# A change to a kernel

A Trainium2 kernel in raw Bass. Each change is traced through the code before it is run; then its result is given, and at the end why.

## The inputs

From the reference program:

~~~python
kernel_name = 'mk_xattn_ffn_d1_seqx_r8_42ee46'
~~~

The reference program's inputs, by name, type and shape:

~~~text
x: float32 [16, 100, 256]
ctx_2048: float32 [16, 1444, 256]
L0_xattn_Wq: float32 [256, 256]
L0_xattn_bq: float32 [256]
L0_xattn_Wkv: float32 [256, 512]
L0_xattn_bkv: float32 [512]
L0_xattn_Wp: float32 [256, 256]
L0_xattn_bp: float32 [256]
L0_ffn_Wr: float32 [256, 8]
L0_ffn_br: float32 [8]
L0_ffn_W1: float32 [256, 1024]
L0_ffn_b1: float32 [1024]
L0_ffn_W2: float32 [1024, 256]
L0_ffn_b2: float32 [256]
L0_ffn_A1: float32 [8, 16, 256]
L0_ffn_B1: float32 [8, 1024, 16]
L0_ffn_A2: float32 [8, 16, 1024]
L0_ffn_B2: float32 [8, 256, 16]
~~~

## The kernel

This version passes the check below. Parts that the changes do not touch are left out, as marked.

~~~python
from contextlib import ExitStack
import concourse.bass as bass
import numpy as np
from concourse import mybir
F32 = mybir.dt.float32
BF16 = mybir.dt.bfloat16
F16 = mybir.dt.float16
ALU = mybir.AluOpType
ACT = mybir.ActivationFunctionType
AX = mybir.AxisListType
RMAX = bass.bass_isa.ReduceOp.max
ds = bass.ds
P = 128
BATCH, SEQ, D = 16, 100, 256
H, HD = 16, 16
NQ = BATCH * SEQ
NK = 16 * 1444
E, R, FF = 8, 16, 1024
DC = D // P
FC = FF // P
LORA_SCALE = 2.0
EPS = 1e-5
QMAX = 127.0
PMAX = 255.0
SMIN = 1e-8
RNE = 12582912.0
HALF_RANGE = 1024.0
QT_TILES = 13
NQP = QT_TILES * P
XTILES = 16
TPS = 4
STEP = TPS * P
Q_STEPS = XTILES // TPS
K_STEPS = NK // STEP
STEPS = Q_STEPS + K_STEPS + 1
RING = 3
LOOP_AT = Q_STEPS + 1
LOOP_N = (STEPS - 1 - RING - LOOP_AT) // RING
BODIES = 12
CHUNKS = 2 * BODIES
CSTEP = 962
CSIZE = NK - (CHUNKS - 1) * CSTEP
CHALF = CSIZE // 2
JOBS = 2 * QT_TILES
BLOCKS, BODY_C = 4, 3
QB = NQ // BLOCKS
GROUPS, GT = 15, 4
BTILES = GROUPS * GT
TILES = BODY_C * BTILES + 1
LASTK = NK - P
DUP = BODY_C * BTILES * P - LASTK
YR = 5
LAG_SUM, LAG_PV = 2, 3
SINGLE = (2, 6, 10, 14)
JOBS_AT = [1 if s in SINGLE else 2 for s in range(GROUPS)]
SHARED = [g for g in range(GROUPS) if g + 2 not in SINGLE]
REGION = BTILES * P
REGIONS = [(0, REGION), (REGION, REGION), (2 * REGION, NK - 2 * REGION)]
KROWS = ((0, 0), (16, 0), (32, 0), (48, 1), (64, 1), (80, 2))
QROWS = ((0, 0), (16, 1), (32, 2), (48, 0), (64, 1), (80, 0))
NROW = 6 * HD
MROW = NROW + 3
ACT_TILES, POOL_TILES = slice(2, 3), slice(3, 4)
VCH = 20
VPARTS = GROUPS // 5
SLOTS_BLOCK = BODY_C * JOBS + 2
SLOTS_HEAD = BLOCKS * SLOTS_BLOCK + 2
assert sum(JOBS_AT) == JOBS and CSIZE % 2 == 0 and DUP == 64
assert Q_STEPS + 1 + RING * LOOP_N <= STEPS - 2
EPI_SLOT = 6
ITEMS = FC * E
BATCH_I = 8
AR, CR = 4, 16
R_STEPS = 8 + 2 * 9 + 1
class Step:
    def __init__(self, first, i=None):
        self.first, self.i = first, i
        self.n = first if i is None else first + RING * i
        self.r = first % RING
    def uses(self, since):
        u = (self.first - since) // RING + 1
        return u if self.i is None else u + self.i
    def __add__(self, k):
        return Step(self.first + k, self.i)
def prep_slots(eng, slot):
    for k in range(-1, LOOP_AT):
        slot(Step(k))
    with eng.Fori(0, LOOP_N) as i:
        for s in range(RING):
            slot(Step(LOOP_AT + s, i))
    for k in range(LOOP_AT + RING * LOOP_N, STEPS + 1):
        slot(Step(k))
def has(k, first=0):
    return k.i is not None or first <= k.first < STEPS
def build(nc, x, ctx, Wq, bq, Wkv, bkv, Wp, bp, Wr, br, W1, b1, W2, b2, A1, B1, A2, B2, out):
    stack = ExitStack()
    with stack:
        def sem(name):
            return stack.enter_context(nc.semaphore(name))
        def dram(name, shape, dt):
            return nc.dram_tensor(name, shape, dt, kind="Internal").ap()
        def tensors(st):
            return lambda name, shape, dt: st.enter_context(nc.sbuf_tensor(name, shape, dt))
        kT_d = dram("kT_parts", (3, D, NK), BF16)
        qT_d = dram("qT_parts", (3, D, XTILES * P), BF16)
        v32_d = dram("v_float", (TILES * P, D), F32)
        v_d = dram("v_int", (H * 9, P, VCH * HD), BF16)
        vx_d = dram("v_int_last", (H, P, HD), BF16)
        x_rows, ctx_rows = x.rearrange("b s d -> (b s) d"), ctx.rearrange("b s d -> (b s) d")
        psum = stack.enter_context(nc.psum_tensor("psum", [P, 8, 512], F32))
        sb = tensors(stack)
        identf = sb("identf", [P, P], F32)
        identb = sb("identb", [P, P], BF16)
        ones = sb("ones", [P, 1], F32)
        ones_x = sb("ones_x", [P, 1], F32)
        sel = sb("sel", [P, HD + 1], F32)
        vabs = sb("vabs", [P, D], F32)
        vscale = sb("vscale", [P, D], F32)
        vinv = sb("vinv", [P, D], F32)
        vmax = sb("vmax", [P, D], F32)
        O = sb("O", [SEQ, BLOCKS * H + 1, BLOCKS, HD], F32)
        with ExitStack() as st:
            sb = tensors(st)
            src = sb("src", [P, RING, TPS, D], F32)
            srcT = sb("srcT", [P, RING, DC, STEP], F32)
            kv = sb("kv", [P, RING, TPS, 2 * D], F32)
            kq = sb("kq", [P, RING, TPS * H, HD], F32)
            kscale = sb("kscale", [P, RING, TPS * H], F32)
# ... lines 129 to 137 left out
            xsq = sb("xsq", [P, QT_TILES, D], F32)
            stat = sb("stat", [P, 3, QT_TILES], F32)
        with ExitStack() as st:
            sb = tensors(st)
            K3 = sb("K3", [P, 2, NK], BF16)
            QT = sb("QT", [P, 3, NQP], BF16)
            mpart = sb("mpart", [P, QT_TILES, CHUNKS], F32)
            mx = sb("mx", [P, 3, QT_TILES], F32)
            m3 = sb("m3", [P, 3, QT_TILES], BF16)
            mT = sb("mT", [3 * QT_TILES, P], BF16)
            vwin = sb("vwin", [P, VPARTS, VCH, HD], BF16)
            vxw = sb("vxw", [P, HD], BF16)
            pv_s = sb("pv_s", [P, QB], F32)
# ... lines 151 to 212 left out
        src_turned, src_copied = sem("src_turned"), sem("src_copied")
        projected, biased = sem("projected"), sem("biased")
        abs_done, scale_done, inv_done, scaled, rounded_k, kprime = (
            sem("abs_done"), sem("scale_done"), sem("inv_done"), sem("scaled"), sem("rounded_k"), sem("kprime"))
        k_turned, part0, rest0, part1, part2 = sem("k_turned"), sem("part0"), sem("rest0"), sem("part1"), sem("part2")
        v_step_max, v_max = sem("v_step_max"), sem("v_max")
        k_stored = [sem(f"k_stored{r}") for r in range(RING)]
        v_stored = [sem(f"v_stored{r}") for r in range(RING)]
        v_absmax, v_scaled = sem("v_absmax"), sem("v_scaled")
        vin_in, vin_scaled, vo_ready, vo_stored = sem("vin_in"), sem("vin_scaled"), sem("vo_ready"), sem("vo_stored")
        vx_in, vx_scaled, vx_round, vx_zero, vx_stored = sem("vx_in"), sem("vx_scaled"), sem("vx_round"), sem("vx_zero"), sem("vx_stored")
        k_in = [sem(f"k_in{r}") for r in range(3)]
        q_in, m_in = sem("q_in"), sem("m_in")
        v_in = [sem(f"v_in{q}") for q in range(VPARTS)]
        vxw_in = sem("vxw_in")
        main_init, ones_ready, ring_init = sem("main_init"), sem("ones_ready"), sem("ring_init")
        s1_ready, s1_free = sem("s1_ready"), sem("s1_free")
        m_step, m3_ready, mt_copied = sem("m_step"), sem("m3_ready"), sem("mt_copied")
# ... lines 231 to 247 left out
        def wait_prep_stores(eng):
            for r in range(RING):
                last = Step(STEPS - 1 - (STEPS - 1 - r) % RING)
                eng.wait_ge(k_stored[r], 48 * last.uses(r))
                eng.wait_ge(v_stored[r], 16 * last.uses(Q_STEPS + (r - Q_STEPS) % RING))
        def kv_psum(j):
            return psum[:, 2 + j, :]
        ct_psum, kt_psum = psum[:, 0:2, :], psum[:, 6:8, :]
        def s1_buf(n):
            return psum[:, 2 * (n % 2):2 * (n % 2) + 2, :]
        def s2_bank(j):
            return psum[:, 4 + j % 2, 0:QB]
        PV, SUM = psum[:, 6, 0:QB], psum[:, 7, 0:QB]
        def block_of(h, b):
            return BLOCKS * h + b
        def groups_before(h, b, c):
            return BODY_C * GROUPS * block_of(h, b) + GROUPS * c
        def tiles_before(h, b, c):
            return TILES * block_of(h, b) + 1 + BTILES * c
        def body_of(h, b, c):
            return BODIES * h + BODY_C * b + c
        PRO_SLOTS = BODIES * JOBS + 2
        def s1_at(h, b, c, pass1):
            if pass1:
                return PRO_SLOTS + SLOTS_HEAD * h + SLOTS_BLOCK * b + JOBS * c
            return PRO_SLOTS + SLOTS_HEAD * (H - 1) + 2 * b
        def bodies(eng, body, head_start=lambda h, pass1: None):
            with eng.Fori(0, H - 1) as h:
                head_start(h, True)
                with eng.Fori(0, BLOCKS) as b:
                    body(h, b, 0, True)
                    with eng.Fori(1, BODY_C) as c:
                        body(h, b, c, True, later=True)
                body(h, None, None, True)
            head_start(H - 1, False)
            with eng.Fori(0, BLOCKS) as b:
                body(H - 1, b, 0, False)
                with eng.Fori(1, BODY_C) as c:
                    body(H - 1, b, c, False, later=True)
        FW = 16 * (10 + E + E * DC)
        T2 = psum[:, 4:6, 0:QB]
        def item(i):
            pair, e, f2 = i // (2 * E), i % (2 * E) // 2, i % 2
            return 2 * pair + f2, e, 2 * (pair % 2) + f2
# ... lines 292 to 398 left out
            def then(ins):
                nonlocal n
                n += 1
                ins.then_inc(r_step, 1)
                dve.wait_ge(r_step, n)
            def per_row(v):
                return v.unsqueeze(2).to_broadcast([SEQ, BATCH, E])
# ... lines 406 to 516 left out
            def t2_batch(b, k):
                pe.wait_ge(c_made, AR + ITEMS * b + BATCH_I * (k + 1))
                if k == 0:
                    pe.wait_ge(t2_copied, b)
                for f2 in range(2):
                    for g in range(4):
                        i = BATCH_I * k + 2 * g + f2
                        f, e, _ = item(i)
                        last = pe.matmul(psum[32 * g:32 * g + R, 4 + e // 4, 0:QB], a2T[:, f, e * R:(e + 1) * R],
                                         act_c[:, i % CR, :], start=(f == 0), stop=(f == FC - 1), skip_group_check=True)
                last.then_inc(t2_done_c, 1)
# ... lines 528 to 569 left out
        def _(sp):
# ... lines 571 to 577 left out
            def key_row(k):
                if k.i is None and k.first == STEPS - 1:
                    return NK - STEP
                return (k.n - Q_STEPS) * STEP
            def load(k):
                if not has(k, Q_STEPS):
                    return
                if k.i is not None or k.first >= Q_STEPS + RING:
                    sp.wait_ge(src_turned, k.n - RING + 1)
                sp.dma_start(src[:, k.r, :, :], ctx_rows[ds(key_row(k), STEP), :].rearrange("(t p) d -> p t d", p=P))\
                    .then_inc(src_in[k.r], 16)
            def store_v(k):
                if not has(k, Q_STEPS):
                    return
                sp.wait_ge(biased, TPS * (k.n + 1))
                if k.i is None and k.first == STEPS - 1:
                    sp.dma_start(v32_d[(TILES - 1) * P:TILES * P, :], kv[:, k.r, TPS - 1, D:2 * D])\
                        .then_inc(v_stored[k.r], 16)
                else:
                    sp.dma_start(v32_d[ds(key_row(k), STEP), :].rearrange("(t p) d -> p t d", p=P),
                                 kv[:, k.r, :, D:2 * D]).then_inc(v_stored[k.r], 16)
            def store_k(k):
                if not has(k):
                    return
                for i, made in enumerate((part0, part1, part2)):
                    sp.wait_ge(made, k.n + 1)
                    sp.sem_inc(sp_passed, 1)
                    new = 0
                    if k.i is None and k.first < Q_STEPS:
                        dst = qT_d[i, :, k.first * STEP:(k.first + 1) * STEP]
                    elif k.i is None and k.first == STEPS - 1:
                        new = STEP - NK % STEP
                        dst = kT_d[i, :, NK - STEP + new:NK]
                    else:
                        dst = kT_d[i, :, ds(key_row(k), STEP)]
                    sp.dma_start(dst.rearrange("(c p) n -> p c n", p=P), part[i][:, k.r, :, new:STEP])\
                        .then_inc(k_stored[k.r], 16)
            def slot(k):
                load(k + RING)
                store_v(k)
                store_k(k + -1)
            prep_slots(sp, slot)
            wait_prep_stores(sp)
            sp.wait_ge(k_turned, STEPS)
            sp.wait_ge(v_max, STEPS - Q_STEPS)
            def load_region(head, parity, r):
                at, size = REGIONS[r]
                for row, i in KROWS:
                    sp.dma_start(K3[row:row + HD, parity, at:at + size],
                                 kT_d[i, ds(head * HD, HD), at:at + size]).then_inc(k_in[r], 16)
            def load_q(head, ring):
                for row, i in QROWS:
                    sp.dma_start(QT[row:row + HD, ring, :], qT_d[i, ds(head * HD, HD), 0:NQP]).then_inc(q_in, 16)
            load_q(0, 0)
            for r in range(3):
                load_region(0, 0, r)
            sp.wait_ge(q_in, 96)
            load_q(1, 1)
            for r in range(3):
                sp.wait_ge(k_in[r], 96)
                load_region(1, 1, r)
            with sp.Fori(0, 9) as c:
                sp.wait_ge(vo_ready, c)
                sp.dma_start(vin[:], v32_d[ds(c * VCH * P, VCH * P), :].rearrange("(t p) d -> p t d", p=P))\
                    .then_inc(vin_in, 16)
                sp.wait_ge(vo_ready, c + 1)
                sp.dma_start(v_d.rearrange("(h c) p n -> c p h n", c=9)[ds(c, 1), :, :, :].rearrange("c p h n -> (c p) h n"),
                             vo[:].rearrange("p h t d -> p h (t d)")).then_inc(vo_stored, 16)
            sp.dma_start(vinx[:], v32_d[(TILES - 1) * P:TILES * P, :]).then_inc(vx_in, 16)
            sp.wait_ge(vx_zero, 1)
            sp.dma_start(vx_d.rearrange("h p d -> p h d"), vox[:]).then_inc(vx_stored, 16)
            sp.wait_ge(vx_stored, 16)
            sp.wait_ge(vo_stored, 16 * 9)
            for q in range(VPARTS):
                sp.dma_start(vwin[:, q, :, :].rearrange("p t d -> p (t d)"), v_d[q, :, :]).then_inc(v_in[q], 16)
            sp.dma_start(vxw[:], vx_d[0, :, :]).then_inc(vxw_in, 16)
            def next_values(h, b, c, last):
                carry = 0 if last else (BODY_C * b + c + 1) // BODIES
                for q in range(VPARTS):
                    sp.wait_ge(pv_done, YR + groups_before(h, b, c) + 5 * (q + 1))
                    sp.dma_start(vwin[:, q, :, :].rearrange("p t d -> p (t d)"),
                                 v_d[ds((h + carry) * 9 + 3 * ((c + 1) % BODY_C) + q, 1), :, :]
                                 .rearrange("a p n -> (a p) n")).then_inc(v_in[q], 16)
            def blocks(h, b, last, refill):
                head = (h if last else h + (b + 1) // BLOCKS)
                for c in range(BODY_C):
                    next_values(h, b, c, last)
                    if c == 0:
                        sp.wait_ge(pv_done_x, block_of(h, b) + 1)
                        sp.dma_start(vxw[:], vx_d[ds(head, 1), :, :].rearrange("a p n -> (a p) n"))\
                            .then_inc(vxw_in, 16)
                    if refill:
                        nxt = (h + 2) % H
                        load_region(nxt, h % 2, c)
            with sp.Fori(0, H - 1) as h:
                sp.wait_ge(q_in, 96 * (h + 2))
                load_q((h + 2) % H, (h + 2) % 3)
                with sp.Fori(0, BLOCKS - 1) as b:
                    blocks(h, b, False, False)
                blocks(h, BLOCKS - 1, False, True)
            with sp.Fori(0, BLOCKS) as b:
                blocks(H - 1, b, True, False)
            sp.wait_ge(s1_free, 2 + s1_at(H - 1, BLOCKS, 0, False) + 2)
            sp.dma_start(x1[:], x.rearrange("b s d -> s b d")).then_inc(x1_in, 16)
            sp.dma_start(wp[:], Wp.rearrange("(c p) n -> p c n", p=P)).then_inc(fw_in, 16)
            sp.dma_start(bp_r[:], bp.partition_broadcast(SEQ)).then_inc(fw_in, 16)
            sp.dma_start(wr[:], Wr.rearrange("(c p) n -> p c n", p=P)).then_inc(fw_in, 16)
            sp.dma_start(br_r[:], br.partition_broadcast(SEQ)).then_inc(fw_in, 16)
            sp.dma_start(w1[:], W1.rearrange("(c p) n -> p c n", p=P)).then_inc(fw_in, 16)
# ... lines 687 to 697 left out
            with sp.Fori(0, BLOCKS) as b:
                sp.wait_ge(block_done, b + 1)
                sp.dma_start(out.rearrange("b s d -> s b d")[:, ds(BLOCKS * b, BLOCKS), :], res[:]).then_inc(out_stored, 16)
            sp.wait_ge(out_stored, 16 * BLOCKS)
        @block.gpsimd
        def _(pool):
            pool.memset(identf[:], 0.0).then_inc(zeroed, 1)
            pool.memset(identb[:], 0.0).then_inc(zeroed, 1)
            pool.memset(sel[:], 0.0).then_inc(zeroed, 1)
            pool.memset(ones[:], 1.0).then_inc(zeroed, 1)
            pool.memset(ones_x[:], 1.0).then_inc(zeroed, 1)
            pool.memset(xn[:, QT_TILES:XTILES, :], 0.0).then_inc(zeroed, 1)
            pool.wait_ge(zeroed, 6)
            pool.memset(xn[NQ % P:P, QT_TILES - 1, :], 0.0).then_inc(zeroed, 1)
            pool.wait_ge(zeroed, 7)
            diag = dict(compare_op=ALU.not_equal, fill=1.0, base=0, pattern=[[-1, P]], channel_multiplier=1)
            pool.affine_select(out=identf[:], in_=identf[:], **diag).then_inc(ident_ready, 1)
            pool.affine_select(out=identb[:], in_=identb[:], **diag).then_inc(ident_ready, 1)
            for g in range(4):
                pool.affine_select(out=sel[:, 0:HD], in_=sel[:, 0:HD], compare_op=ALU.not_equal, fill=1.0,
                                   base=-32 * g, pattern=[[-1, HD]], channel_multiplier=1).then_inc(zeroed, 1)
                pool.wait_ge(zeroed, 8 + 2 * g)
                pool.affine_select(out=sel[:, HD:HD + 1], in_=sel[:, HD:HD + 1], compare_op=ALU.not_equal, fill=1.0,
                                   base=-32 * g, pattern=[[-1, 1]], channel_multiplier=1).then_inc(zeroed, 1)
                pool.wait_ge(zeroed, 9 + 2 * g)
            pool.memset(ones_x[0:DUP, :], 0.0).then_inc(ident_ready, 1)
            def slot(k):
                if has(k):
# ... lines 726 to 730 left out
                    for t in range(TPS):
                        last = pool.tensor_tensor(
                            out3[:, t, :, :], view[:, t, :, :],
                            kinv[:, k.r, t * H:(t + 1) * H].unsqueeze(2).to_broadcast([P, H, HD]), ALU.mult)
                    last.then_inc(scaled, 1)
                    pool.wait_ge(rounded_k, k.n + 1)
                    pool.tensor_tensor(kq[:, k.r, :, :], kq[:, k.r, :, :],
                                       kscale[:, k.r, :].unsqueeze(2).to_broadcast([P, TPS * H, HD]), ALU.mult)\
                        .then_inc(kprime, 1)
                j = k + -1
                if has(j):
                    pool.wait_ge(part1, j.n + 1)
                    if j.i is not None or j.first >= RING:
# ... lines 744 to 746 left out
            prep_slots(pool, slot)
            pool.wait_ge(v_max, STEPS - Q_STEPS)
            pool.partition_all_reduce(vabs[:], vmax[:], P, RMAX).then_inc(v_absmax, 1)
            pool.wait_ge(k_turned, STEPS)
            wait_prep_stores(pool)
            pool.wait_ge(v_scaled, 2)
# ... lines 753 to 756 left out
            pool.wait_ge(vx_in, 16)
            pool.tensor_tensor(vinx[:], vinx[:], vinv[:], ALU.mult).then_inc(vx_scaled, 1)
            pool.wait_ge(vx_round, 1)
            pool.memset(vox[0:DUP, :, :], 0.0).then_inc(vx_zero, 1)
            two_ones = float(np.array([0x3F803F80], np.uint32).view(np.float32)[0])
            for parity in range(2):
                pool.memset(K3[NROW:MROW, parity, :].bitcast(F32), two_ones).then_inc(ones_ready, 1)
            pool.wait_ge(vx_stored, 16)
            pool.wait_ge(vo_stored, 16 * 9)
# ... lines 766 to 793 left out
        def _(act):
# ... lines 795 to 798 left out
            act.mul(bq_r[:], bq_r[:], HD ** -0.5).then_inc(wq_scaled, 1)
            def slot(k):
                j = k + 1
                if has(j):
                    act.wait_ge(src_turned, j.n + 1)
                    if j.i is not None or j.first >= RING:
                        act.wait_ge(projected, TPS * (j.n - RING + 1))
                    act.activation(srcT[:, j.r, :, :], ct_psum, ACT.Copy).then_inc(src_copied, 1)
                j = k + -1
                if has(j):
                    act.wait_ge(k_turned, j.n + 1)
                    if j.i is not None or j.first >= RING:
                        act.wait_ge(k_stored[j.r], 48 * (j.uses(j.r) - 1))
                        act.wait_ge(part2, j.n - RING + 1)
                    act.activation(part[0][:, j.r, :, :], kt_psum, ACT.Copy).then_inc(part0, 1)
                    act.wait_ge(rest0, j.n + 1)
                    act.activation(part[1][:, j.r, :, :], rest[:, j.r, :, :], ACT.Copy).then_inc(part1, 1)
            prep_slots(act, slot)
            def mt_copy(head, at):
                act.wait_ge(s1_ready, at + 2)
                act.wait_ge(m_in, 16 * head)
                act.activation(mT[:], psum[0:3 * QT_TILES, 0, :].bitcast(BF16)[:, 0:P], ACT.Copy)\
                    .then_inc(mt_copied, 1)
                act.wait_ge(mt_copied, head + 1)
                act.sem_inc(s1_free, 2)
                act.dma_start(QT[NROW:MROW, head % 3, :].rearrange("r (t c) -> r t c", c=P), mT[:]).then_inc(m_in, 16)
            mt_copy(0, PRO_SLOTS - 2)
            act.wait_ge(vx_stored, 16)
# ... lines 827 to 831 left out
            def convert(before, g):
                act.wait_ge(halved, YR + g + 1 + before)
                tiles = xh[:, g % YR, ACT_TILES, :]
                act.activation(tiles.bitcast(BF16), tiles, ACT.Copy, bias=-HALF_RANGE).then_inc(conv_a, 1)
            def body(h, b, c, pass1, later=False):
                if b is None:
                    mt_copy(h + 1, s1_at(h, BLOCKS, 0, True))
# ... lines 839 to 869 left out
        def _(dve):
# ... lines 871 to 892 left out
            def slot(k):
                if has(k):
# ... lines 895 to 912 left out
                    dve.wait_ge(scale_done, k.n + 1)
                    dve.reciprocal(kinv[:, k.r, :], kscale[:, k.r, :]).then_inc(inv_done, 1)
                    if not query:
                        dve.wait_ge(v_max, k.n - Q_STEPS)
                        dve.tensor_reduce(vmax4[:], kv[:, k.r, :, D:2 * D].rearrange("p t d -> p d t"), AX.X,
                                          ALU.max, apply_absolute_value=True).then_inc(v_step_max, 1)
# ... lines 919 to 925 left out
                if has(k):
                    if not query:
                        dve.wait_ge(v_step_max, k.n - Q_STEPS + 1)
                        dve.tensor_tensor(vmax[:], vmax[:], vmax4[:], ALU.max).then_inc(v_max, 1)
                    dve.wait_ge(scaled, k.n + 1)
                    dve.tensor_scalar(kq[:, k.r, :, :], kq[:, k.r, :, :], RNE, -RNE, ALU.add, ALU.add)\
                        .then_inc(rounded_k, 1)
            prep_slots(dve, slot)
            dve.wait_ge(v_absmax, 1)
            dve.tensor_scalar(vscale[:], vabs[:], 1.0 / QMAX, SMIN, ALU.mult, ALU.max).then_inc(v_scaled, 1)
            dve.wait_ge(v_scaled, 1)
            dve.reciprocal(vinv[:], vscale[:]).then_inc(v_scaled, 1)
            dve.wait_ge(k_turned, STEPS)
            dve.memset(PV, 0.0).then_inc(main_init, 1)
            dve.memset(SUM, 1.0).then_inc(main_init, 1)
            wait_prep_stores(dve)
            def job(cp, t, j, at, n):
                dve.wait_ge(s1_ready, at + n + 1)
                dve.tensor_reduce(mpart[:, t, ds(2 * cp + j, 1)], s1_buf(n)[:, :, 0:CHALF], AX.XY, ALU.max)\
                    .then_inc(s1_free, 1)
            def maxima(head, at):
                dve.wait_ge(s1_free, 2 + at)
                steps = 5 * head
                dve.tensor_reduce(mx[:, 0, :], mpart[:], AX.X, ALU.max).then_inc(m_step, 1)
                dve.wait_ge(m_step, steps + 1)
                dve.tensor_scalar(mx[:, 1, :], mx[:, 0, :], -1.0, float(np.log(PMAX)), ALU.mult, ALU.add)\
                    .then_inc(m_step, 1)
                dve.wait_ge(m_step, steps + 2)
                dve.wait_ge(mt_copied, head)
                dve.tensor_copy(m3[:, 0, :], mx[:, 1, :]).then_inc(m_step, 1)
                dve.wait_ge(m_step, steps + 3)
                dve.tensor_tensor(mx[:, 2, :], mx[:, 1, :], m3[:, 0, :], ALU.subtract).then_inc(m_step, 1)
                dve.wait_ge(m_step, steps + 4)
                dve.tensor_copy(m3[:, 1, :], mx[:, 2, :]).then_inc(m_step, 1)
                dve.wait_ge(m_step, steps + 5)
                dve.tensor_tensor(m3[:, 2, :], mx[:, 2, :], m3[:, 1, :], ALU.subtract).then_inc(m3_ready, 1)
            with dve.Fori(0, 9) as cp:
                for n in range(JOBS):
                    job(cp, n % QT_TILES, n // QT_TILES, JOBS * cp, n)
                dve.wait_ge(vin_scaled, cp + 1)
                dve.wait_ge(vo_stored, 16 * cp)
                dve.tensor_scalar(vo[:].rearrange("p h t d -> p t h d"), vin[:].rearrange("p t (h d) -> p t h d", h=H),
                                  RNE, -RNE, ALU.add, ALU.add).then_inc(vo_ready, 1)
            dve.wait_ge(vx_scaled, 1)
            dve.tensor_scalar(vox[:].rearrange("p h d -> p (h d)"), vinx[:], RNE, -RNE, ALU.add, ALU.add)\
# ... lines 971 to 975 left out
            def outputs(B, at, n):
                dve.wait_ge(s1_ready, at + n + 2)
                view = s1_buf(n)[0:SEQ, 0, 0:32 * BLOCKS].rearrange("p (s k) -> p s k", k=32)
                dve.reciprocal(rsum[:], view[:, :, HD]).then_inc(rsum_done, 1)
                dve.wait_ge(rsum_done, B + 1)
                dve.tensor_tensor(O[:, ds(B, 1), :, :].rearrange("p a s d -> p (a s) d"), view[:, :, 0:HD],
                                  rsum[:].unsqueeze(2).to_broadcast([SEQ, BLOCKS, HD]), ALU.mult).then_inc(s1_free, 2)
            def convert(before, g):
                dve.wait_ge(halved, YR + g + 1 + before)
                tiles = xh[:, g % YR, 0:2 if g % GROUPS in SHARED else GT, :]
                dve.tensor_scalar(tiles.bitcast(BF16), tiles, -HALF_RANGE, None, ALU.add).then_inc(conv_v, 1)
            def body(h, b, c, pass1, later=False):
                if b is None:
# ... lines 989 to 1014 left out
        def _(pe):
# ... lines 1016 to 1020 left out
            def slot(k):
# ... lines 1022 to 1033 left out
                if has(k):
                    query = k.i is None and k.first < Q_STEPS
                    width = D if query else 2 * D
                    pe.wait_ge(src_copied, k.n + 1)
                    for t in range(TPS):
                        if k.i is not None or k.first >= 1:
                            pe.wait_ge(biased, TPS * (k.n - 1) + t + 1)
                        for c in range(DC):
                            w = wq[:, c, :] if query else wkv[:, c, :]
# ... lines 1043 to 1050 left out
                    for c in range(DC):
                        for t in range(TPS):
                            rows = kq[:, j.r, t * H + c * H // DC:t * H + (c + 1) * H // DC, :].rearrange("p h d -> p (h d)")
                            last = pe.transpose(kt_psum[:, c, t * P:(t + 1) * P], rows, identf[:])
                    last.then_inc(k_turned, 1)
            prep_slots(pe, slot)
            def job(head, cp, t, j, at, n):
                pe.wait_ge(s1_free, at + n + 1)
                for k in range(2):
                    last = pe.matmul(s1_buf(n)[:, k, 0:CHALF], QT[0:NROW, head % 3, t * P:(t + 1) * P],
                                     K3[0:NROW, head % 2, ds((2 * cp + j) * CSTEP + k * CHALF, CHALF)],
                                     start=True, stop=True)
                last.then_inc(s1_ready, 1)
            def maxima(head, at):
                pe.wait_ge(m3_ready, head + 1)
                pe.wait_ge(s1_free, at + 2)
                pe.transpose(psum[0:3 * QT_TILES, 0, :].bitcast(BF16)[:, 0:P], m3[:].rearrange("p a t -> p (a t)"),
                             identb[:]).then_inc(s1_ready, 2)
            pe.wait_ge(main_init, 2)
            pe.wait_ge(q_in, 96)
            pe.wait_ge(k_in[0], 96)
            pe.wait_ge(k_in[1], 96)
            pe.wait_ge(k_in[2], 96)
            pe.wait_ge(src_copied, STEPS)
            pe.wait_ge(biased, TPS * STEPS)
            pe.wait_ge(rest0, STEPS)
            pe.sem_inc(s1_free, 2)
            pe.sem_inc(exp_done, 2)
            pe.sem_inc(summed, YR - LAG_SUM)
            pe.sem_inc(halved, YR)
            pe.sem_inc(pv_done, YR - LAG_PV)
            pe.sem_inc(conv_v, LAG_PV - 2)
            pe.sem_inc(conv_a, len(SHARED) - 2)
            pe.sem_inc(conv_p, len(SHARED))
            with pe.Fori(0, BODIES) as cp:
                for n in range(JOBS):
                    job(0, cp, n % QT_TILES, n // QT_TILES, JOBS * cp, n)
            maxima(0, PRO_SLOTS - 2)
            pe.wait_ge(ones_ready, 2)
            pe.wait_ge(ring_init, 2)
            pe.wait_ge(v_in[VPARTS - 1], 16)
            def turn_out(B, at, n):
                pe.wait_ge(evicted, 2 * (B + 1))
                pe.wait_ge(s1_free, at + n + 1)
                for s in range(BLOCKS):
                    pe.matmul(s1_buf(n)[0:SEQ, 0, 32 * s:32 * s + HD], pv_s[:, s * SEQ:(s + 1) * SEQ], sel[:, 0:HD],
                              start=True, stop=True, skip_group_check=True)
                    last = pe.matmul(s1_buf(n)[0:SEQ, 0, 32 * s + HD:32 * s + HD + 1], sum_s[:, s * SEQ:(s + 1) * SEQ],
                                     sel[:, HD:HD + 1], start=True, stop=True, skip_group_check=True)
                last.then_inc(s1_ready, 2)
            def sum_group(T, g, start):
                if g >= 0:
                    pe.wait_ge(exp_done, 2 + T + GT * (g + 1))
                for j in range(GT):
                    last = pe.matmul(SUM[32 * j:32 * j + 1, :], ones[:], y[:, g % YR, j, :],
                                     start=(start and j > 0), stop=True, skip_group_check=True)
                last.then_inc(summed, 1)
            def value_group(before, g, start):
                if g >= 0 and g % 5 == 0:
                    pe.wait_ge(v_in[g // 5], 16 * (before + 1))
                pe.wait_ge(conv_v, LAG_PV + g + 1 + GROUPS * before)
                if g % GROUPS in SHARED:
                    count = SHARED.index(g % GROUPS) + 1 + len(SHARED) * (before + (1 if g >= 0 else 0))
# ... lines 1114 to 1120 left out
            def body(h, b, c, pass1, later=False):
# ... lines 1122 to 1127 left out
                T = tiles_before(h, b, c)
                queries = QT[0:MROW, h % 3, ds(b * QB, QB)]
                done = extra = 0
                def score_tile(s, j):
                    if s < GROUPS:
                        t = GT * s + j
                        pe.wait_ge(exp_done, T + t + 1)
                        pe.matmul(s2_bank(j), K3[0:MROW, h % 2, ds(c * REGION + t * P, P)], queries,
                                  start=True, stop=True).then_inc(s2_ready, 1)
                def next_jobs(count):
                    nonlocal done
                    for _ in range(count if pass1 else 0):
                        job(h + 1, BODY_C * b + c, done % QT_TILES, done // QT_TILES, at, done + extra)
                        done += 1
                for s in range(GROUPS):
                    if s == GROUPS // 2 and pass1 and not later:
                        pe.wait_ge(k_in[1], 96 * (h + 2))
                        pe.wait_ge(k_in[2], 96 * (h + 2))
                    if s == 0 and not later:
                        pe.wait_ge(exp_done, T + 1)
                        pe.matmul(s2_bank(1), K3[0:MROW, h % 2, LASTK:NK], queries, start=True, stop=True)\
                            .then_inc(s2_ready, 1)
                    score_tile(s, 0)
                    g = s - LAG_SUM
# ... lines 1152 to 1176 left out
                    next_jobs(JOBS_AT[s] - 1)
                    if not later and s == EPI_SLOT:
                        turn_out(block_of(h, b), at, done)
                        extra = 2
            def head_start(h, pass1):
                pe.wait_ge(m_in, 16 * (h + 1))
                pe.wait_ge(k_in[1], 96 * (h + 1))
                pe.wait_ge(k_in[2], 96 * (h + 1))
                if pass1:
                    pe.wait_ge(q_in, 96 * (h + 2))
                    pe.wait_ge(k_in[0], 96 * (h + 2))
                else:
                    pe.wait_ge(k_in[0], 96 * (h + 1))
                pe.sem_inc(pe_passed, 1)
            bodies(pe, body, head_start)
            pe.wait_ge(exp_done, 2 + tiles_before(H, 0, 0) - 1)
            for g in range(-LAG_SUM, 0):
                sum_group(0, g, False)
            for g in range(-LAG_PV, 0):
# ... lines 1196 to 1198 left out
_INS = ['x', 'ctx_2048', 'L0_xattn_Wq', 'L0_xattn_bq', 'L0_xattn_Wkv', 'L0_xattn_bkv', 'L0_xattn_Wp', 'L0_xattn_bp',
        'L0_ffn_Wr', 'L0_ffn_br', 'L0_ffn_W1', 'L0_ffn_b1', 'L0_ffn_W2', 'L0_ffn_b2', 'L0_ffn_A1', 'L0_ffn_B1',
        'L0_ffn_A2', 'L0_ffn_B2']
_OUTS = [((16, 100, 256), 'float32')]
def kernel(**inputs):
# ... lines 1204 to 1209 left out
    for name in _INS:
        a = _np.ascontiguousarray(inputs[name])
        arrays[f"in_{name}_dram"] = a
        args.append(nc.dram_tensor(f"in_{name}_dram", a.shape, _mybir.dt.from_np(a.dtype), kind="ExternalInput").ap())
    for i, (shape, dtype) in enumerate(_OUTS):
        dt = _mybir.dt.from_np(_np.dtype(dtype))
        args.append(nc.dram_tensor(f"out_{i}_dram", shape, dt, kind="ExternalOutput").ap())
# ... lines 1217 to 1221 left out
~~~

## The check

Each version is built for the chip and then run in the instruction-level simulator with its race detector on. The run must end, and the outputs must be finite and agree with the reference within bounds. A version can fail by a data race, a semaphore race, a deadlock, NaN or inf, wrong values, a read of memory that it has not written, or a refusal by the build. The simulator fills memory that was never written with NaN and refuses most reads of bytes that still belong to an earlier tile.

## Change 1, to the kernel above

~~~diff
--- before.py
+++ after.py
@@ -60,6 +60,9 @@
 QROWS = ((0, 0), (16, 1), (32, 2), (48, 0), (64, 1), (80, 0))
 NROW = 6 * HD
 MROW = NROW + 3
+SROWS = (0, 16, 32, 64, 80, 96)
+HALVES = ((0, 48), (64, 112))
+QS_PARTS = ((0, 7), (7, QT_TILES))
 ACT_TILES, POOL_TILES = slice(2, 3), slice(3, 4)
 VCH = 20
 VPARTS = GROUPS // 5
@@ -103,6 +106,7 @@
             return lambda name, shape, dt: st.enter_context(nc.sbuf_tensor(name, shape, dt))
         kT_d = dram("kT_parts", (3, D, NK), BF16)
         qT_d = dram("qT_parts", (3, D, XTILES * P), BF16)
+        qi_d = dram("q_int", (D, NQP), BF16)
         v32_d = dram("v_float", (TILES * P, D), F32)
         v_d = dram("v_int", (H * 9, P, VCH * HD), BF16)
         vx_d = dram("v_int_last", (H, P, HD), BF16)
@@ -118,6 +122,9 @@
         vscale = sb("vscale", [P, D], F32)
         vinv = sb("vinv", [P, D], F32)
         vmax = sb("vmax", [P, D], F32)
+        qint = sb("qint", [P, QT_TILES, D], BF16)
+        qintT = sb("qintT", [P, DC, NQP], BF16)
+        qstep = sb("qstep", [P, H, XTILES], F32)
         O = sb("O", [SEQ, BLOCKS * H + 1, BLOCKS, HD], F32)
         with ExitStack() as st:
             sb = tensors(st)
@@ -141,6 +148,8 @@
             sb = tensors(st)
             K3 = sb("K3", [P, 2, NK], BF16)
             QT = sb("QT", [P, 3, NQP], BF16)
+            QS = sb("QS", [P, NQP], BF16)
+            K1 = sb("K1", [P, 2, 512], BF16)
             mpart = sb("mpart", [P, QT_TILES, CHUNKS], F32)
             mx = sb("mx", [P, 3, QT_TILES], F32)
             m3 = sb("m3", [P, 3, QT_TILES], BF16)
@@ -221,6 +230,9 @@
         v_absmax, v_scaled = sem("v_absmax"), sem("v_scaled")
         vin_in, vin_scaled, vo_ready, vo_stored = sem("vin_in"), sem("vin_scaled"), sem("vo_ready"), sem("vo_stored")
         vx_in, vx_scaled, vx_round, vx_zero, vx_stored = sem("vx_in"), sem("vx_scaled"), sem("vx_round"), sem("vx_zero"), sem("vx_stored")
+        qi_kept, qs_kept, qi_turned, qi_copied, qi_stored = (
+            sem("qi_kept"), sem("qs_kept"), sem("qi_turned"), sem("qi_copied"), sem("qi_stored"))
+        k1_in, qs_in = [sem(f"k1_in{j}") for j in range(2)], [sem(f"qs_in{j}") for j in range(2)]
         k_in = [sem(f"k_in{r}") for r in range(3)]
         q_in, m_in = sem("q_in"), sem("m_in")
         v_in = [sem(f"v_in{q}") for q in range(VPARTS)]
@@ -253,6 +265,8 @@
         def kv_psum(j):
             return psum[:, 2 + j, :]
         ct_psum, kt_psum = psum[:, 0:2, :], psum[:, 6:8, :]
+        def qi_psum(c):
+            return psum[:, 2 * c:2 * c + 2, :].rearrange("p a n -> p (a n)").bitcast(BF16)
         def s1_buf(n):
             return psum[:, 2 * (n % 2):2 * (n % 2) + 2, :]
         def s2_bank(j):
@@ -617,7 +631,10 @@
                 store_v(k)
                 store_k(k + -1)
             prep_slots(sp, slot)
+            sp.wait_ge(qi_copied, DC)
+            sp.dma_start(qi_d.rearrange("(c p) n -> p c n", p=P), qintT[:]).then_inc(qi_stored, 16)
             wait_prep_stores(sp)
+            sp.wait_ge(qi_stored, 16)
             sp.wait_ge(k_turned, STEPS)
             sp.wait_ge(v_max, STEPS - Q_STEPS)
             def load_region(head, parity, r):
@@ -628,6 +645,21 @@
             def load_q(head, ring):
                 for row, i in QROWS:
                     sp.dma_start(QT[row:row + HD, ring, :], qT_d[i, ds(head * HD, HD), 0:NQP]).then_inc(q_in, 16)
+            def load_qs(head, piece):
+                first, end = QS_PARTS[piece]
+                for row in SROWS:
+                    sp.dma_start(QS[row:row + HD, first * P:end * P], qi_d[ds(head * HD, HD), first * P:end * P])\
+                        .then_inc(qs_in[piece], 16)
+            def load_k1(head, cp, j):
+                for k, (top, end) in enumerate(HALVES):
+                    keys = ds((2 * cp + j) * CSTEP + k * CHALF, CHALF)
+                    sp.dma_start(K1[top:end, j, 0:CHALF], kT_d[:, ds(head * HD, HD), keys]).then_inc(k1_in[j], 16)
+            def after_job(slot):
+                sp.wait_ge(s1_ready, slot + 1)
+            for piece in range(2):
+                load_qs(0, piece)
+            for j in range(2):
+                load_k1(0, 0, j)
             load_q(0, 0)
             for r in range(3):
                 load_region(0, 0, r)
@@ -640,20 +672,48 @@
                 sp.wait_ge(vo_ready, c)
                 sp.dma_start(vin[:], v32_d[ds(c * VCH * P, VCH * P), :].rearrange("(t p) d -> p t d", p=P))\
                     .then_inc(vin_in, 16)
+                after_job(JOBS * c + QT_TILES - 1)
+                load_k1(0, c + 1, 0)
+                after_job(JOBS * c + JOBS - 1)
+                load_k1(0, c + 1, 1)
                 sp.wait_ge(vo_ready, c + 1)
                 sp.dma_start(v_d.rearrange("(h c) p n -> c p h n", c=9)[ds(c, 1), :, :, :].rearrange("c p h n -> (c p) h n"),
                              vo[:].rearrange("p h t d -> p h (t d)")).then_inc(vo_stored, 16)
             sp.dma_start(vinx[:], v32_d[(TILES - 1) * P:TILES * P, :]).then_inc(vx_in, 16)
             sp.wait_ge(vx_zero, 1)
             sp.dma_start(vx_d.rearrange("h p d -> p h d"), vox[:]).then_inc(vx_stored, 16)
+            for c in range(9, BODIES):
+                after_job(JOBS * c + QT_TILES - 1)
+                load_k1((c + 1) // BODIES, (c + 1) % BODIES, 0)
+                if c == BODIES - 1:
+                    after_job(JOBS * c + QT_TILES + QS_PARTS[0][1] - 1)
+                    load_qs(1, 0)
+                after_job(JOBS * c + JOBS - 1)
+                load_k1((c + 1) // BODIES, (c + 1) % BODIES, 1)
+                if c == BODIES - 1:
+                    load_qs(1, 1)
             sp.wait_ge(vx_stored, 16)
             sp.wait_ge(vo_stored, 16 * 9)
             for q in range(VPARTS):
                 sp.dma_start(vwin[:, q, :, :].rearrange("p t d -> p (t d)"), v_d[q, :, :]).then_inc(v_in[q], 16)
             sp.dma_start(vxw[:], vx_d[0, :, :]).then_inc(vxw_in, 16)
-            def next_values(h, b, c, last):
+            def next_values(h, b, c, last, head_end):
                 carry = 0 if last else (BODY_C * b + c + 1) // BODIES
+                base = s1_at(h, b, c, True) + 2
+                nxt = BODY_C * b + c + 1
+                head = h + 1 + nxt // BODIES
                 for q in range(VPARTS):
+                    if not last and q == 0:
+                        after_job(base + QT_TILES - 1)
+                        load_k1(head % H, nxt % BODIES, 0)
+                    if not last and q == 1 and head_end:
+                        after_job(base + QT_TILES + QS_PARTS[0][1] - 1)
+                        load_qs((h + 2) % H, 0)
+                    if not last and q == 2:
+                        after_job(base + JOBS - 1)
+                        load_k1(head % H, nxt % BODIES, 1)
+                        if head_end:
+                            load_qs((h + 2) % H, 1)
                     sp.wait_ge(pv_done, YR + groups_before(h, b, c) + 5 * (q + 1))
                     sp.dma_start(vwin[:, q, :, :].rearrange("p t d -> p (t d)"),
                                  v_d[ds((h + carry) * 9 + 3 * ((c + 1) % BODY_C) + q, 1), :, :]
@@ -661,7 +721,7 @@
             def blocks(h, b, last, refill):
                 head = (h if last else h + (b + 1) // BLOCKS)
                 for c in range(BODY_C):
-                    next_values(h, b, c, last)
+                    next_values(h, b, c, last, refill and c == BODY_C - 1)
                     if c == 0:
                         sp.wait_ge(pv_done_x, block_of(h, b) + 1)
                         sp.dma_start(vxw[:], vx_d[ds(head, 1), :, :].rearrange("a p n -> (a p) n"))\
@@ -734,6 +794,8 @@
                             kinv[:, k.r, t * H:(t + 1) * H].unsqueeze(2).to_broadcast([P, H, HD]), ALU.mult)
                     last.then_inc(scaled, 1)
                     pool.wait_ge(rounded_k, k.n + 1)
+                    if k.i is None and k.first < Q_STEPS:
+                        pool.wait_ge(qi_kept, k.first + 1)
                     pool.tensor_tensor(kq[:, k.r, :, :], kq[:, k.r, :, :],
                                        kscale[:, k.r, :].unsqueeze(2).to_broadcast([P, TPS * H, HD]), ALU.mult)\
                         .then_inc(kprime, 1)
@@ -814,6 +876,9 @@
                     act.wait_ge(rest0, j.n + 1)
                     act.activation(part[1][:, j.r, :, :], rest[:, j.r, :, :], ACT.Copy).then_inc(part1, 1)
             prep_slots(act, slot)
+            act.wait_ge(qi_turned, 1)
+            for c in range(DC):
+                act.activation(qintT[:, c, :], qi_psum(c)[:, 0:NQP], ACT.Copy).then_inc(qi_copied, 1)
             def mt_copy(head, at):
                 act.wait_ge(s1_ready, at + 2)
                 act.wait_ge(m_in, 16 * head)
@@ -930,6 +995,14 @@
                     dve.wait_ge(scaled, k.n + 1)
                     dve.tensor_scalar(kq[:, k.r, :, :], kq[:, k.r, :, :], RNE, -RNE, ALU.add, ALU.add)\
                         .then_inc(rounded_k, 1)
+                    if query:
+                        dve.tensor_scalar(qstep[:, :, TPS * k.first:TPS * (k.first + 1)],
+                                          kscale[:, k.r, :].rearrange("p (t h) -> p h t", t=TPS), -1.0, None, ALU.mult)\
+                            .then_inc(qs_kept, 1)
+                        n = min(TPS, QT_TILES - TPS * k.first)
+                        dve.wait_ge(rounded_k, k.n + 1)
+                        dve.tensor_copy(qint[:, TPS * k.first:TPS * k.first + n, :].rearrange("p t d -> p (t d)"),
+                                        kq[:, k.r, 0:n * H, :].rearrange("p h d -> p (h d)")).then_inc(qi_kept, 1)
             prep_slots(dve, slot)
             dve.wait_ge(v_absmax, 1)
             dve.tensor_scalar(vscale[:], vabs[:], 1.0 / QMAX, SMIN, ALU.mult, ALU.max).then_inc(v_scaled, 1)
@@ -945,19 +1018,21 @@
                     .then_inc(s1_free, 1)
             def maxima(head, at):
                 dve.wait_ge(s1_free, 2 + at)
-                steps = 5 * head
+                steps = 6 * head
                 dve.tensor_reduce(mx[:, 0, :], mpart[:], AX.X, ALU.max).then_inc(m_step, 1)
                 dve.wait_ge(m_step, steps + 1)
-                dve.tensor_scalar(mx[:, 1, :], mx[:, 0, :], -1.0, float(np.log(PMAX)), ALU.mult, ALU.add)\
-                    .then_inc(m_step, 1)
+                dve.tensor_tensor(mx[:, 2, :], mx[:, 0, :],
+                                  qstep[:, ds(head, 1), 0:QT_TILES].rearrange("p a t -> p (a t)"), ALU.mult).then_inc(m_step, 1)
                 dve.wait_ge(m_step, steps + 2)
+                dve.tensor_scalar(mx[:, 1, :], mx[:, 2, :], float(np.log(PMAX)), None, ALU.add).then_inc(m_step, 1)
+                dve.wait_ge(m_step, steps + 3)
                 dve.wait_ge(mt_copied, head)
                 dve.tensor_copy(m3[:, 0, :], mx[:, 1, :]).then_inc(m_step, 1)
-                dve.wait_ge(m_step, steps + 3)
+                dve.wait_ge(m_step, steps + 4)
                 dve.tensor_tensor(mx[:, 2, :], mx[:, 1, :], m3[:, 0, :], ALU.subtract).then_inc(m_step, 1)
-                dve.wait_ge(m_step, steps + 4)
+                dve.wait_ge(m_step, steps + 5)
                 dve.tensor_copy(m3[:, 1, :], mx[:, 2, :]).then_inc(m_step, 1)
-                dve.wait_ge(m_step, steps + 5)
+                dve.wait_ge(m_step, steps + 6)
                 dve.tensor_tensor(m3[:, 2, :], mx[:, 2, :], m3[:, 1, :], ALU.subtract).then_inc(m3_ready, 1)
             with dve.Fori(0, 9) as cp:
                 for n in range(JOBS):
@@ -1054,11 +1129,23 @@
                             last = pe.transpose(kt_psum[:, c, t * P:(t + 1) * P], rows, identf[:])
                     last.then_inc(k_turned, 1)
             prep_slots(pe, slot)
-            def job(head, cp, t, j, at, n):
+            pe.wait_ge(src_copied, STEPS)
+            pe.wait_ge(biased, TPS * STEPS)
+            pe.wait_ge(qi_kept, Q_STEPS)
+            for c in range(DC):
+                for t in range(QT_TILES):
+                    last = pe.transpose(qi_psum(c)[:, t * P:(t + 1) * P], qint[:, t, c * P:(c + 1) * P], identb[:])
+            last.then_inc(qi_turned, 1)
+            def job(head, cp, t, j, at, n, first=False):
+                if t == 0:
+                    pe.wait_ge(k1_in[j], 32 * (BODIES * head + cp + 1))
+                for piece in range(2):
+                    if first and j == 0 and t == QS_PARTS[piece][0]:
+                        pe.wait_ge(qs_in[piece], 96 * (head + 1))
                 pe.wait_ge(s1_free, at + n + 1)
                 for k in range(2):
-                    last = pe.matmul(s1_buf(n)[:, k, 0:CHALF], QT[0:NROW, head % 3, t * P:(t + 1) * P],
-                                     K3[0:NROW, head % 2, ds((2 * cp + j) * CSTEP + k * CHALF, CHALF)],
+                    top, end = HALVES[k]
+                    last = pe.matmul(s1_buf(n)[:, k, 0:CHALF], QS[top:end, t * P:(t + 1) * P], K1[top:end, j, 0:CHALF],
                                      start=True, stop=True)
                 last.then_inc(s1_ready, 1)
             def maxima(head, at):
@@ -1067,10 +1154,6 @@
                 pe.transpose(psum[0:3 * QT_TILES, 0, :].bitcast(BF16)[:, 0:P], m3[:].rearrange("p a t -> p (a t)"),
                              identb[:]).then_inc(s1_ready, 2)
             pe.wait_ge(main_init, 2)
-            pe.wait_ge(q_in, 96)
-            pe.wait_ge(k_in[0], 96)
-            pe.wait_ge(k_in[1], 96)
-            pe.wait_ge(k_in[2], 96)
             pe.wait_ge(src_copied, STEPS)
             pe.wait_ge(biased, TPS * STEPS)
             pe.wait_ge(rest0, STEPS)
@@ -1084,7 +1167,7 @@
             pe.sem_inc(conv_p, len(SHARED))
             with pe.Fori(0, BODIES) as cp:
                 for n in range(JOBS):
-                    job(0, cp, n % QT_TILES, n // QT_TILES, JOBS * cp, n)
+                    job(0, cp, n % QT_TILES, n // QT_TILES, JOBS * cp, n, first=True)
             maxima(0, PRO_SLOTS - 2)
             pe.wait_ge(ones_ready, 2)
             pe.wait_ge(ring_init, 2)
@@ -1137,12 +1220,9 @@
                 def next_jobs(count):
                     nonlocal done
                     for _ in range(count if pass1 else 0):
-                        job(h + 1, BODY_C * b + c, done % QT_TILES, done // QT_TILES, at, done + extra)
+                        job(h + 1, BODY_C * b + c, done % QT_TILES, done // QT_TILES, at, done + extra, not later)
                         done += 1
                 for s in range(GROUPS):
-                    if s == GROUPS // 2 and pass1 and not later:
-                        pe.wait_ge(k_in[1], 96 * (h + 2))
-                        pe.wait_ge(k_in[2], 96 * (h + 2))
                     if s == 0 and not later:
                         pe.wait_ge(exp_done, T + 1)
                         pe.matmul(s2_bank(1), K3[0:MROW, h % 2, LASTK:NK], queries, start=True, stop=True)\
@@ -1180,13 +1260,9 @@
                         extra = 2
             def head_start(h, pass1):
                 pe.wait_ge(m_in, 16 * (h + 1))
-                pe.wait_ge(k_in[1], 96 * (h + 1))
-                pe.wait_ge(k_in[2], 96 * (h + 1))
-                if pass1:
-                    pe.wait_ge(q_in, 96 * (h + 2))
-                    pe.wait_ge(k_in[0], 96 * (h + 2))
-                else:
-                    pe.wait_ge(k_in[0], 96 * (h + 1))
+                pe.wait_ge(q_in, 96 * (h + 1))
+                for r in range(3):
+                    pe.wait_ge(k_in[r], 96 * (h + 1))
                 pe.sem_inc(pe_passed, 1)
             bodies(pe, body, head_start)
             pe.wait_ge(exp_done, 2 + tiles_before(H, 0, 0) - 1)
~~~

### Trace

1. The hunks in order.
 - Constants: SROWS, HALVES, QS_PARTS.
 - DRAM `qi_d`; SBUF `qint`, `qintT`, `qstep`, `QS`, `K1`.
 - Semaphores `qi_kept`, `qs_kept`, `qi_turned`, `qi_copied`, `qi_stored`, `k1_in`, `qs_in`; view `qi_psum` on banks 0-3.
 - SP: store of `qintT`; `load_qs`, `load_k1`, `after_job`; a new argument to `next_values`.
 - Pool: extra wait on `qi_kept` before kq is rescaled.
 - ACT: two copies from PSUM to `qintT`.
 - DVE: `qstep` and `qint` written in query slots; `maxima` takes 6 steps instead of 5.
 - PE: 26 transposes; `job` reads QS and K1; the waits on `q_in` and `k_in` before the first jobs go; the waits on `k_in[1]`, `k_in[2]` at `s == GROUPS // 2` go; `head_start` now waits for `q_in` and `k_in` at 96 * (h + 1).

2. Query integers. After `rounded_k`, DVE waits for `rounded_k >= k.n + 1`, then copies `kq[:, k.r, 0:n * H, :]`. For k = 0..2, n = 4; for k = 3, n = min(4, 13 - 12) = 1, so tiles 0..12 are filled. Could Pool rescale kq in place first? `pool.wait_ge(qi_kept, k.first + 1)` comes before the rescale. Values up to 127 are exact in bf16.

3. `qstep` is [P, 16, 16], written in 4-column pieces for k = 0..3, all 16 columns. The kscale index is t * H + h, and "p (t h) -> p h t" with t = 4 matches. `qs_kept` is never waited on, yet `maxima` reads `qstep`. The later `qi_kept` on the same strict-FIFO engine precedes kprime, then `k_turned`, for which DVE waits before the main part. So the data is there. The sign is right: max times -scale plus ln 255.

4. Transposes into banks 0-3. Each output is 256 bytes, 8 per bank, 13 in two banks. PE waits for `src_copied` STEPS (banks 0-1), `biased` TPS * STEPS (banks 2-5) and `qi_kept` 4. ACT reads after `qi_turned`. Can job 0 overwrite bank 0 before ACT has read it? The job waits for `k1_in[0] >= 32`; SP issued that DMA after `sp.wait_ge(qi_copied, DC)`. Ordered.

5. Job shapes. CSIZE = 23104 - 23 * 962 = 978 and CHALF = 489, inside K1's 512 columns and one bank. Rows 0:48 and 64:112 hold SROWS 0,16,32 and 64,80,96, against the three K parts of 16 rows. The two row positions write different banks. The last key read is 23 * 962 + 978 = 23104. The K1 load has a [48, 489] destination and a [3, 16, 489] source; the kept `act.dma_start(QT[NROW:MROW, ...]` line pairs [3, 13, 128] with [39, 128], so unequal dimension lists of equal count already build.

6. K1 refill in the prologue. In body c, j = 0 jobs occupy slots 26c..26c+12. SP waits for `s1_ready >= 26c + 13`, then loads K1[:, 0] for c + 1. PE had waited for `k1_in[0] >= 32(c + 1)` before those jobs, so the previous count was complete before the new load was issued. The same holds for j = 1 at 26c + 26. At c = 11 the head becomes 1, chunk 0. The count for head 1, cp 0 is 32 * 13, which matches.

7. K1 and QS refill in the main bodies. In the first body of a block, JOBS_AT gives 2,2,1,2,2,2,1 = 12 jobs up to s = 6, then `turn_out` takes two slots. Job 12 is therefore slot at + 14, and `base + QT_TILES - 1` = at + 2 + 12. Correct. The `at` of later bodies is in left-out lines. QS piece 0 is replaced after job 19 (t = 6, j = 1), piece 1 after job 25. Their `qs_in` waits at 96 * (head + 1) precede the next replacement. Could SP hold PE up? At q = 2 SP waits, before `load_k1`, only for the current body's 26 jobs, whose K1 data was loaded a body earlier. PE does not need the pending values until later. No cycle appears.

8. `maxima`: `m_step` gains six per head: reduce, multiply, add, copy, subtract, copy. The waits steps + 1 to steps + 6 match. `mx[:, 2, :]` is rewritten only after the add that read it.

9. Removed waits on `q_in`. SP waits for `q_in >= 96 * (h + 2)` before `load_q` of head h + 2. The PE wait at 96 * (h + 1) can thus be met only by completed earlier loads. Clean.

10. Removed waits on `k_in`. Which waits separate successive loads on `k_in[r]`? Head 0 and head 1 are separated by `sp.wait_ge(k_in[r], 96)`. In the main loop, `load_region(nxt, h % 2, c)` follows `pv_done` and `s1_ready` waits; SP has no `k_in` wait there.
 - Before the change, PE in head 0 waited for `k_in[0] >= 192` in `head_start(0, True)` and for `k_in[1]`, `k_in[2] >= 192` at s = 7 of the first bodies. Head 2's regions are loaded at b = 3 of head 0, after `pv_done` from later PE work, so head 1's loads were known complete.
 - After the change, `head_start(0)` waits for only 96. Jobs read K1, whose loads use other semaphores. Head 0's scores read parity 0, already loaded.

11. Head 1 with numbers. `k_in[0]` stands at 96. Head 1's six DMAs will bring 96 more. During block 3 of head 0, SP issues six DMAs for head 2, another 96, with no earlier wait for `k_in[0] >= 192`. PE then reaches `head_start(1)` and waits for `k_in[0] >= 192`. By the `k_in` waits alone, either load's increments could supply part of that count. The Trainium skill's DMA page warns of exactly this: with two DMAs in flight on one semaphore, the later one's early completions may fill the count, and completion is not FIFO per issuing engine.

12. Could another chain close it? `q_in >= 192` at SP says nothing of K3's DMAs, issued after `load_q(1, 1)`. `k1_in` completions do not cover them either. A middle head, 7: its wait is 768 while head 8's load is already issued. Head 15: its wait is 1536 while the head 0 refill from h = 14 is issued. The same counts on `k_in[0]` hold at every head from 1. In practice the older load has had a whole head of time, so values would likely be right, but the `k_in` waits alone do not establish the order. Lines 1152 to 1176 and 687 to 697 are left out and no wait in them is assumed.

13. Space. The persistent growth is 6656 + 6656 + 1024 = 14336 bytes and the main scope grows 3328 + 2048. The full total cannot be formed from the printed lines. The final unused K1 and QS refills are waited for in no printed line; what later reuses those bytes is left out.

14. Weighing. Arithmetic, slots, banks and the new buffers hold. The fault met first should be the `k_in` wait in `head_start(1)`. If no edge separates those loads, it exists on every schedule. The forecast is a semaphore race. The remaining doubt is whether the detector accepts the long separation in time.

Verdict before the run: it fails with a semaphore race (chance of passing: 22 in 100).

### Result

The version failed with a semaphore race.

~~~text
SemaphoreRace: The program ends on core 0 but no engine of the core is ordered after these semaphore increments. Wait for each on core 0 before the program ends (a plain Pool drain also waits for Pool's own DMAs):
  semaphore $153 k1_in0: SP (I-1062) (incremented it to 6160), SP (I-1067) (incremented it to 6176)
  semaphore $154 k1_in1: SP (I-1108) (incremented it to 6160), SP (I-1113) (incremented it to 6176)
~~~

## Trying a fix

The message names increments no engine observes before the end: k1_in0 and k1_in1 to 6160 and 6176. Each load_k1 adds 32. PE's last job wait, head 15 and cp 11, asks for 32 * 192 = 6144. SP's last refill at h = 14 wraps to head 0 and adds the 193rd load, 6176. The change's load_k1 calls in next_values set this off. qs_in has the same shape: PE waits to 1536, the wrapped load ends at 1632, though the message does not name it. A repair must observe these totals, if it keeps the last loads. SP can do so after the h loop, before the value loads of head 15, so that later users of those bytes are ordered too. Steps 10 to 12 also name a `k_in` completion that no earlier `k_in` wait observes, which the message does not report; one SP wait before each region refill establishes that order.

~~~diff
--- before.py
+++ after.py
@@ -729,4 +729,5 @@
                     if refill:
                         nxt = (h + 2) % H
+                        sp.wait_ge(k_in[c], 96 * (h + 2))
                         load_region(nxt, h % 2, c)
             with sp.Fori(0, H - 1) as h:
@@ -736,4 +737,7 @@
                     blocks(h, b, False, False)
                 blocks(h, BLOCKS - 1, False, True)
+            for j in range(2):
+                sp.wait_ge(k1_in[j], 32 * (BODIES * H + 1))
+                sp.wait_ge(qs_in[j], 96 * (H + 1))
             with sp.Fori(0, BLOCKS) as b:
                 blocks(H - 1, b, True, False)
~~~

SP now observes 6176 on both k1_in semaphores and 1632 on both qs_in semaphores, all from DMAs it has already issued, so no wait can block for good. The k_in wait asks only for loads through head h + 1, issued before it. No space is added. The remaining risk is a second fault hidden by the end-of-program report, such as a wrong value. A pass is likely. Chance of passing: 84 in 100.

The patched version passed the check.

The patched version, with the waits at 6176 and 1632, satisfies the check; it was not run on a chip. The two `k1_in` waits at 6176 order SP after the increments that the message names, and so cure the reported fault, while the useless last loads stay. "A repair must observe these totals" is shown by the message for `k1_in` only, since it names no `qs_in` increment. No run tested the `k_in` hunk or the `qs_in` waits alone. "before the value loads of head 15" is not exact: `carry` loads its first windows at h = 14. The last `k_in` and `q_in` refills also reach 1632, against printed waits up to 1536.

## Why change 1 failed

The rule comes from the message: some engine must be ordered after every DMA's semaphore increment before the program ends. A prefetch that no job uses still needs that order, and a wait for its full count gives it. Before the change there was no K1 refill to wait for, because the jobs read QT and K3.

On a chip harm is unlikely (not run): a whole head of work follows the refill and nothing reads it. Without the added waits, no printed wait on `k1_in` or `qs_in` asks for its full count before that memory is reused; the later layout is left out.

The trace in hindsight. The right outcome was forecast from a wrong cause. Steps 10 to 12 decided on `k_in`, and step 14 called that "The fault met first"; the message names `k1_in0` and `k1_in1`. The patched version adds a `k_in` wait together with the others, so its pass does not settle whether the `k_in` order was missing. Step 13 did see the real gap, "The final unused K1 and QS refills are waited for in no printed line", but did not total the increments against the largest wait and left it out of the weighing. The doubt in step 7 about later bodies' `at` rested on left-out lines.

To carry over. When a prefetch loop is added whose last trip loads data nobody will use, total each semaphore's increments and compare them with the largest value any engine waits for before the program ends, and before the buffer's memory is reused. Where the total is larger, show what else orders an engine after the last increments, or add a wait for the total.
